# A change to a kernel

A Trainium2 kernel in Tile for eight cores. Each change is traced through the code before it is run; then its result is given, and at the end why.

## The inputs

From the reference program:

~~~python
kernel_name = 'mk_prb_d2_jaxref_r8_26be14'
~~~

The reference program's inputs, by name, type and shape, before any split over the cores:

~~~text
L0_attn_x: bfloat16 [32, 256, 128]
L0_attn_Wq: bfloat16 [128, 128]
L0_attn_bq: bfloat16 [128]
L0_attn_Wk: bfloat16 [128, 128]
L0_attn_bk: bfloat16 [128]
L0_attn_Wv: bfloat16 [128, 128]
L0_attn_bv: bfloat16 [128]
L0_attn_Wo: bfloat16 [128, 128]
L0_attn_bo: bfloat16 [128]
L0_ffn_gate_w: bfloat16 [8, 128]
L0_ffn_wg: bfloat16 [8, 128, 176]
L0_ffn_wu: bfloat16 [8, 128, 176]
L0_ffn_wd: bfloat16 [8, 176, 128]
L0_ffn_swg: bfloat16 [128, 352]
L0_ffn_swu: bfloat16 [128, 352]
L0_ffn_swd: bfloat16 [352, 128]
L1_attn_Wq: bfloat16 [128, 128]
L1_attn_bq: bfloat16 [128]
L1_attn_Wk: bfloat16 [128, 128]
L1_attn_bk: bfloat16 [128]
L1_attn_Wv: bfloat16 [128, 128]
L1_attn_bv: bfloat16 [128]
L1_attn_Wu: bfloat16 [128, 128]
L1_attn_bu: bfloat16 [128]
L1_attn_Wo: bfloat16 [128, 128]
L1_attn_bo: bfloat16 [128]
L1_attn_scale: bfloat16 [128]
L1_ffn_w_router: bfloat16 [8, 128]
L1_ffn_w1: bfloat16 [8, 128, 512]
L1_ffn_b1: bfloat16 [8, 512]
L1_ffn_w2: bfloat16 [8, 512, 128]
L1_ffn_b2: bfloat16 [8, 128]
~~~

## The kernel

This version passes the check below. Lines that stand in the diff are not repeated here, as marked.

~~~python
import numpy as np
import concourse.tile as tile
import concourse.bass as bass
from concourse import mybir
AF = mybir.ActivationFunctionType
ALU = mybir.AluOpType
BF = mybir.dt.bfloat16
F32 = mybir.dt.float32
U32 = mybir.dt.uint32
PSUM = bass.MemoryType.PSUM
ENG = mybir.EngineType
def input_shard_spec():
    return {"L0_attn_x": (("core_a", "core_b", "hbm"), None, None)}
def kernel(tc, ins, outs):
    nc = tc.nc
    NI0, NI1 = 11, 32
    H = 512
# ... lines 18 to 24 stand in the diff
    def ff(name):
        return psf.tile([128, H], F32, name=name, tag="ff")
    def ff4(name):
# ... lines 28 to 33 stand in the diff
                          0.5 * (ii[:, None] <= ii[None, :]), np.tile(np.arange(8), (128, 1))], axis=1).astype(np.float32)
    tb = const.tile([128, 520], BF, name="tb")
    tab_d = nc.inline_tensor(tab, name="tab_d")
    nc.gpsimd.dma_start(out=tb[:, 0:128], in_=tab_d[:, 0:128])
    ident, bd8, bd16, tri, iota8 = tb[:, 0:128], tb[:, 128:256], tb[:, 256:384], tb[:, 384:512], tb[:, 512:520]
    xrows = ins["L0_attn_x"].rearrange("b s c -> (b s) c")
    x_sb = [const.tile([128, 4, 128], BF, name="x_sb%d" % h) for h in range(2)]
    for h in range(2):
        nc.sync.dma_start(out=x_sb[h][:].rearrange("p (b u) c -> p b (u c)", b=2), in_=xrows[h * H:(h + 1) * H, :].rearrange("(b p u) c -> p b (u c)", b=2, u=2))
    w0n = const.tile([128, 4, 128], BF, name="w0n")
    for j, n in enumerate(("Wk", "Wv", "Wq", "Wo")):
        nc.sync.dma_start(out=w0n[:, j, :], in_=ins["L0_attn_" + n][:, :])
    grw = const.tile([16, 128], BF, name="grw")
    nc.sync.dma_start(out=grw[0:8, :], in_=ins["L0_ffn_gate_w"][:, :])
    nc.sync.dma_start(out=grw[8:16, :], in_=ins["L1_ffn_w_router"][:, :])
    cb = const.tile([128, 5], F32, name="cb")
    kvb = const.tile([2, 2, 256], BF, name="kvb")
    nc.vector.memset(kvb[:, :, 0:128], 1.0)
    nc.vector.memset(kvb[:, :, 128:256], 0.0)
    def col(j, n):
        nc.gpsimd.dma_start(out=cb[:, j:j + 1], in_=ins[n][:].unsqueeze(1))
    def rowbc(name):
        t = const.tile([1, 4, 128], BF, name=name + "_r")
        nc.gpsimd.dma_start(out=t[:], in_=ins[name][:].unsqueeze(0).unsqueeze(0).broadcast_to([1, 4, 128]))
        return t
    col(0, "L0_attn_bq")
    nc.gpsimd.dma_start(out=kvb[0:1, :, 0:128], in_=ins["L0_attn_bk"][:].unsqueeze(0).unsqueeze(0).broadcast_to([1, 2, 128]))
    nc.gpsimd.dma_start(out=kvb[0:1, :, 128:256], in_=ins["L0_attn_bv"][:].unsqueeze(0).unsqueeze(0).broadcast_to([1, 2, 128]))
    bo0 = rowbc("L0_attn_bo")
    nc.gpsimd.dma_start(out=tb[:, 128:520], in_=tab_d[:, 128:520])
    col(1, "L1_attn_bq")
    col(2, "L1_attn_bk")
    col(3, "L1_attn_scale")
    swg = const.tile([128, 352], BF, name="swg")
    swu = const.tile([128, 352], BF, name="swu")
    swd = const.tile([128, 3, 128], BF, name="swd")
    wg = const.tile([128, 8 * 176], BF, name="wg")
    wu = const.tile([128, 8 * 176], BF, name="wu")
    wd = const.tile([128, NI0, 128], BF, name="wd")
    nc.sync.dma_start(out=swg[:], in_=ins["L0_ffn_swg"][:, :])
    nc.sync.dma_start(out=swu[:], in_=ins["L0_ffn_swu"][:, :])
    nc.sync.dma_start(out=swd[:, 0:2, :], in_=ins["L0_ffn_swd"][0:256, :].rearrange("(k p) h -> p k h", p=128))
    nc.sync.dma_start(out=swd[0:96, 2, :], in_=ins["L0_ffn_swd"][256:352, :])
    nc.sync.dma_start(out=wg[:].rearrange("c (e i) -> c e i", e=8), in_=ins["L0_ffn_wg"].rearrange("e c i -> c e i"))
    nc.sync.dma_start(out=wu[:].rearrange("c (e i) -> c e i", e=8), in_=ins["L0_ffn_wu"].rearrange("e c i -> c e i"))
    nc.sync.dma_start(out=wd[:], in_=ins["L0_ffn_wd"].rearrange("e (j i) h -> (e j) i h", i=NI0))
    w1n = const.tile([128, 5, 128], BF, name="w1n")
    for j, n in enumerate(("Wq", "Wk", "Wv", "Wu", "Wo")):
        nc.sync.dma_start(out=w1n[:, j, :], in_=ins["L1_attn_" + n][:, :])
    w1 = const.tile([128, 8 * 512], BF, name="w1")
    nc.sync.dma_start(out=w1[:].rearrange("c (e d) -> c e d", e=8), in_=ins["L1_ffn_w1"].rearrange("e c d -> c e d"))
    w2 = const.tile([128, NI1, 128], BF, name="w2")
    nc.sync.dma_start(out=w2[:], in_=ins["L1_ffn_w2"].rearrange("e (j i) c -> (e j) i c", i=NI1))
    bv1 = rowbc("L1_attn_bv")
    bo1 = rowbc("L1_attn_bo")
    bu1 = const.tile([1, 128], BF, name="bu1")
    nc.gpsimd.dma_start(out=bu1[:], in_=ins["L1_attn_bu"][:].unsqueeze(0))
    b1 = const.tile([128, NI1], BF, name="b1")
    nc.gpsimd.dma_start(out=b1[:], in_=ins["L1_ffn_b1"].rearrange("e (j i) -> (e j) i", i=NI1))
    b2 = const.tile([128, 128], BF, name="b2")
    nc.vector.memset(b2[:], 0.0)
    nc.gpsimd.dma_start(out=b2[:].rearrange("(e j) c -> e j c", j=16)[:, 0, :], in_=ins["L1_ffn_b2"][:, :])
    ones = const.tile([2, H], BF, name="ones")
    nc.vector.memset(ones[:], 1.0)
    eps_ln = const.tile([128, 1], F32, name="eps_ln")
    nc.vector.memset(eps_ln[:], 1e-5)
    expo = const.tile([128, 8], F32, name="expo")
    nc.vector.memset(expo[:, 0:4], -0.5)
# ... lines 102 to 189 stand in the diff
    nc.vector.bn_aggr(out=gmv[:], in_=gst[:])
    gc = work.tile([16, 128], F32, name="gc")
    nc.vector.tensor_scalar(out=gc[:], in0=grw[:], scalar1=gmv[:, 0:1], scalar2=None, op0=ALU.subtract)
# ... lines 193 to 341 stand in the diff
            mm(p[:, t, :], xmT[h][:, tl(t)], wv1, False, t == 3)
        tv = wk2.tile([128, 4, 128], BF, name="tv")
        nc.scalar.activation(tv[:], p[:], AF.Tanh, scale=0.5)
        v1 = work.tile([128, 4, 128], BF, name="v1_%d" % h)
        nc.vector.scalar_tensor_tensor(out=v1[:], in0=tv[:], scalar=1.0, in1=p[:], op0=ALU.add, op1=ALU.mult)
        yield
        p = at("up1")
        mm(p[:], bu1[:], ones[0:1, :], True, False)
        mm(p[:], wu1, xmT[h][:], False, True)
        tu = wk2.tile([128, H], BF, name="tu")
        nc.scalar.activation(tu[:], p[:], AF.Tanh, scale=0.5)
        u1 = work.tile([128, H], BF, name="u1_%d" % h)
        nc.vector.scalar_tensor_tensor(out=u1[:], in0=tu[:], scalar=1.0, in1=p[:], op0=ALU.add, op1=ALU.mult)
        yield "route"
        p = at("kTp", (128, 2, 128), BF)
        for b in range(2):
            nc.tensor.transpose(p[:, b, :], k1[:, tl(2 * b)], ident)
        kk = wk2.tile([128, 2, 128], BF, name="kk")
        nc.vector.tensor_copy(kk[:], p[:])
        yield
        p = at("sp", (128, 2, 128))
        for b in range(2):
            mm(p[:, b, :], kk[:, b, :], v1[:, 2 * b, :], True, True)
        s1 = wk2.tile([128, 2, 128], BF, name="s1")
        nc.vector.tensor_tensor(out=s1[:], in0=p[:], in1=bd16.unsqueeze(1).broadcast_to([128, 2, 128]), op=ALU.mult)
        yield
        en = [None] * 4
        def energy(t, g):
            p = at("ep", (128, 4, 128))
            mm(p[:], k1[:, tl(t)], qx[h][:, 4 * g:4 * g + 4, tl(t)], True, True)
            if g == 0:
                en[t] = wk2.tile([128, 8, 128], BF, name="en")
            nc.vector.tensor_tensor(out=en[t][:, 4 * g:4 * g + 4, :], in0=p[:], in1=tri.unsqueeze(1).broadcast_to([128, 4, 128]), op=ALU.mult)
        osb = work.tile([128, 4, 128], F32, name="osb%d" % h)
        ss = work.tile([128, 4], F32, name="ss%d" % h)
        def values(t):
            op = at("op", (128, 128))
            odd = t % 2 == 1
            if odd:
                mm(op[:], q1[:, tl(t)], s1[:, t // 2, :], True, False)
            for e in range(8):
                es = slice(16 * e, 16 * e + 16)
                mm(op[:, es], en[t][:, e, :], v1[:, t, es], not odd, (not odd) or e == 7)
            nc.vector.tensor_copy(osb[:, t, :], op[:])
            sq = hp.tile([128, 128], BF, name="sq")
            nc.scalar.activation(sq[:], op[:], AF.Square, accum_out=ss[:, t:t + 1])
# ... lines 388 to 400 stand in the diff
        yield
        yield
        yield
        nc.vector.tensor_scalar(out=ri[:], in0=ri[:], scalar1=1e-8, scalar2=None, op0=ALU.add)
        nc.vector.reciprocal(ri[:], ri[:])
        on = wk2.tile([128, 4, 128], BF, name="on")
# ... lines 407 to 443 stand in the diff
        every = work.tile([128, 8, H], BF, name="every%d" % h)
        with tc.collective(replica_groups=[list(range(8))], shared_outs=[every[:]], sems=1) as cc:
            (recv,) = cc.sems
            cc.remote_dma_broadcast_einops(every[:], ob[:].rearrange("p t c -> p (t c)"), remote_sem=recv, repeat="R p f -> S p R f")
            cc.wait_inc(recv, 16, acquire=[every[:]])
# ... lines 449 to 510 stand in the diff
~~~

## The check

Each version is built for the chip and then run in the instruction-level simulator with its race detector on. The run must end, and the outputs must be finite and agree with the reference within bounds. A version can fail by a data race, a semaphore race, a deadlock, NaN or inf, wrong values, a read of memory that it has not written, or a refusal by the build. The simulator fills memory that was never written with NaN and refuses most reads of bytes that still belong to an earlier tile. Tile gives a tile its slot at its first write; tiles of one tag take their slots in the order in which the code first writes them, while other ready work may be reordered; a deadlock over slots is found when the kernel is built.

## Change 1, to the kernel above

~~~diff
--- before.py
+++ after.py
@@ -18,7 +18,7 @@
     const = tc.alloc_tile_pool(name="const", bufs=1)
     work = tc.alloc_tile_pool(name="work", bufs=1)
     wk2 = tc.alloc_tile_pool(name="wk2", bufs=2)
-    hp = tc.alloc_tile_pool(name="hp", bufs=4)
+    hp = tc.alloc_tile_pool(name="hp", bufs=12)
     psy = tc.alloc_tile_pool(name="psy", bufs=1, space=PSUM)
     psf = tc.alloc_tile_pool(name="psf", bufs=4, space=PSUM)
     psa = tc.alloc_tile_pool(name="psa", bufs=2, space=PSUM)
@@ -28,6 +28,8 @@
         return psf.tile([128, H], BF, name=name, tag="ff")
     def at(name, shape=(128, H), dt=F32):
         return psa.tile(list(shape), dt, name=name, tag="at")
+    order = tc.manual_schedule(engines={ENG.Activation, ENG.PE, ENG.DVE, ENG.Pool})
+    order.__enter__()
     nc.scalar.preload_act_table_set("natural_log_exp_and_others")
     ii = np.arange(128)
     tab = np.concatenate([np.eye(128), ii[:, None] // 8 == ii[None, :] // 8, 0.5 * (ii[:, None] // 16 == ii[None, :] // 16),
@@ -102,88 +104,118 @@
     nc.vector.memset(expo[:, 4:8], 0.5)
     neg1 = const.tile([128, 1], F32, name="neg1")
     nc.vector.memset(neg1[:], -1.0)
-    y0, y1, x1, wb0, wb1, xnT, xmT = [None] * 2, [None] * 2, [None] * 2, [None] * 2, [None] * 2, [None] * 2, [None] * 2
-    xm_, q0, mo, lg0 = [None] * 2, [None] * 2, [None] * 2, [None] * 2
-    last_act = [None]
+    y0, y1, x1, wb1, xnT, xmT, q0 = ([None] * 2 for _ in range(7))
     def mm(out, lhsT, rhs, start, stop):
         nc.tensor.matmul(out, lhsT, rhs, start=start, stop=stop)
-    def st2(t, base=0):
-        o = base + (t // 2) * 256 + t % 2
+    def st2(t):
+        o = (t // 2) * 256 + t % 2
         return slice(o, o + 255, 2)
     def tl(t):
         return slice(t * 128, (t + 1) * 128)
-    def stats(src, mv, n=4):
-        st = wk2.tile([128, n, 6], F32, name="st")
-        for t in range(n):
+    def stats(src, mv):
+        st = wk2.tile([128, 4, 6], F32, name="st")
+        for t in range(4):
             nc.vector.bn_stats(out=st[:, t, :], in_=src[:, t, :])
-        for t in range(n):
+        for t in range(4):
             nc.vector.bn_aggr(out=mv[:, t, :], in_=st[:, t, :])
-    def normalise(src, xn, mv, rs, eng=nc.vector):
-        for t in range(4):
-            eng.tensor_scalar(out=xn[:, t, :], in0=src[:, t, :], scalar1=mv[:, t, 0:1], scalar2=rs[:, t:t + 1], op0=ALU.subtract, op1=ALU.mult)
-    def transpose4(src, name):
-        p = at(name, (128, H), BF)
+    def normalise(src, xn, mv, rs):
+        for t in range(4):
+            nc.vector.tensor_scalar(out=xn[:, t, :], in0=src[:, t, :], scalar1=mv[:, t, 0:1], scalar2=rs[:, t:t + 1], op0=ALU.subtract, op1=ALU.mult)
+    def transpose4(src, p):
         for t in range(4):
             nc.tensor.transpose(p[:, tl(t)], src[:, t, :], ident)
         return p
-    def router(lg, pre):
-        mx = wk2.tile([128, 4, 8], F32, name=pre + "mx")
-        ix = wk2.tile([128, 4, 8], U32, name=pre + "ix")
-        for t in range(4):
+    def route1(lg, pre, n):
+        mx = wk2.tile([128, n, 8], F32, name=pre + "mx")
+        ix = wk2.tile([128, n, 8], U32, name=pre + "ix")
+        for t in range(n):
             nc.vector.max(out=mx[:, t, :], in_=lg[:, t, :])
-        for t in range(4):
+        for t in range(n):
             nc.vector.max_index(out=ix[:, t, :], in_max=mx[:, t, :], in_values=lg[:, t, :])
-        d = wk2.tile([128, 4], F32, name=pre + "d")
+        d = wk2.tile([128, n], F32, name=pre + "d")
         nc.vector.tensor_tensor(out=d[:], in0=mx[:, :, 1], in1=mx[:, :, 0], op=ALU.subtract)
-        th = wk2.tile([128, 4], F32, name=pre + "th")
+        th = wk2.tile([128, n], F32, name=pre + "th")
         nc.scalar.activation(th[:], d[:], AF.Tanh, scale=0.5)
-        fx = wk2.tile([128, 4, 2], F32, name=pre + "fx")
+        fx = wk2.tile([128, n, 2], F32, name=pre + "fx")
         nc.vector.tensor_copy(fx[:], ix[:, :, 0:2])
-        oh = [wk2.tile([128, 4, 8], F32, name=pre + "oh%d" % k) for k in range(2)]
+        oh = wk2.tile([128, 2, n, 8], F32, name=pre + "oh")
         for k in range(2):
-            nc.vector.tensor_tensor(out=oh[k][:], in0=iota8.unsqueeze(1).broadcast_to([128, 4, 8]), in1=fx[:, :, k:k + 1].broadcast_to([128, 4, 8]), op=ALU.is_equal)
-        yield
-        w = wk2.tile([128, 2, 4], F32, name=pre + "w")
+            nc.vector.tensor_tensor(out=oh[:, k], in0=iota8.unsqueeze(1).broadcast_to([128, n, 8]), in1=fx[:, :, k:k + 1].broadcast_to([128, n, 8]), op=ALU.is_equal)
+        return th, oh
+    def route2(th, oh, pre, n):
+        w = wk2.tile([128, 2, n], F32, name=pre + "w")
         nc.vector.tensor_scalar(out=w[:, 0, :], in0=th[:], scalar1=-0.5, scalar2=0.5, op0=ALU.mult, op1=ALU.add)
         nc.vector.tensor_scalar(out=w[:, 1, :], in0=th[:], scalar1=0.5, scalar2=0.5, op0=ALU.mult, op1=ALU.add)
-        den = wk2.tile([128, 4], F32, name=pre + "den")
+        den = wk2.tile([128, n], F32, name=pre + "den")
         nc.vector.scalar_tensor_tensor(out=den[:], in0=w[:, 0, :], scalar=1e-20, in1=w[:, 1, :], op0=ALU.add, op1=ALU.add)
         nc.vector.reciprocal(den[:], den[:])
-        nc.vector.tensor_tensor(out=w[:], in0=w[:], in1=den[:].unsqueeze(1).broadcast_to([128, 2, 4]), op=ALU.mult)
-        ws = wk2.tile([128, 4, 8], F32, name=pre + "ws")
+        nc.vector.tensor_tensor(out=w[:], in0=w[:], in1=den[:].unsqueeze(1).broadcast_to([128, 2, n]), op=ALU.mult)
         for k in range(2):
-            nc.vector.tensor_tensor(out=oh[k][:], in0=oh[k][:], in1=w[:, k, :].unsqueeze(2).broadcast_to([128, 4, 8]), op=ALU.mult)
-        nc.vector.tensor_tensor(out=ws[:], in0=oh[0][:], in1=oh[1][:], op=ALU.add)
-        wr = wk2.tile([128, 4, 8, 16], BF, name=pre + "wr")
-        nc.vector.tensor_copy(wr[:].rearrange("p t e j -> p (t e) j"), ws[:].rearrange("p t e -> p (t e)").unsqueeze(2).broadcast_to([128, 32, 16]))
-        yield
+            nc.vector.tensor_tensor(out=oh[:, k], in0=oh[:, k], in1=w[:, k, :].unsqueeze(2).broadcast_to([128, n, 8]), op=ALU.mult)
+        ws = wk2.tile([128, n, 8], BF, name=pre + "ws")
+        nc.vector.tensor_tensor(out=ws[:], in0=oh[:, 0], in1=oh[:, 1], op=ALU.add)
+        wr = wk2.tile([128, n, 8, 16], BF, name=pre + "wr")
+        nc.vector.tensor_copy(wr[:].rearrange("p t e j -> p (t e) j"), ws[:].rearrange("p t e -> p (t e)").unsqueeze(2).broadcast_to([128, n * 8, 16]))
+        return wr
+    def route3(wr, pre, h=0):
         p = at(pre + "wbp")
         for t in range(4):
-            mm(p[:, tl(t)], wr[:, t, :, :].rearrange("p e j -> p (e j)"), ident, True, True)
+            mm(p[:, tl(t)], wr[:, 4 * h + t, :, :].rearrange("p e j -> p (e j)"), ident, True, True)
         wb = work.tile([128, H], BF, name=pre + "wb", bufs=2)
         nc.scalar.activation(wb[:], p[:], AF.Copy)
         return wb
     mv0 = [work.tile([128, 4, 2], F32, name="mv0_%d" % h) for h in range(2)]
     rs0 = [work.tile([128, 4], F32, name="rs0_%d" % h) for h in range(2)]
     xn = [work.tile([128, 4, 128], BF, name="xn%d" % h) for h in range(2)]
-    warm = ff("warm")
-    for _ in range(6):
-        mm(warm[:], ones[:, 0:128], ones[:], True, True)
+    y0[1] = psy.tile([128, 4, 128], F32, name="y0_1", tag="y1")
+    y0[0] = psy.tile([128, 4, 128], F32, name="y0_0", tag="y0")
+    def warm(n):
+        for _ in range(n):
+            mm(y0[1][:], ones[:, 0:128], ones[:], True, True)
+    warm(6)
+    w0 = const.tile([128, 512], BF, name="w0")
+    wkv0, wq0, wo0 = w0[:, 0:256], w0[:, 256:384], w0[:, 384:512]
+    p = at("w0T", (128, H), BF)
+    for j in range(3):
+        nc.tensor.transpose(p[:, tl(j)], w0n[:, j, :], ident)
+    warm(2)
     for h in range(2):
         stats(x_sb[h], mv0[h])
+    for h in range(2):
         nc.scalar.activation(rs0[h][:], mv0[h][:, :, 1], AF.Ln, bias=eps_ln[:])
         nc.scalar.activation(rs0[h][:], rs0[h][:], AF.Exp, scale=-0.5)
+        if h == 0:
+            nc.scalar.activation(w0[:, 0:384], p[:, 0:384], AF.Copy)
         normalise(x_sb[h], xn[h], mv0[h], rs0[h])
-    p = ff4("w0T")
-    for j in range(4):
-        nc.tensor.transpose(p[:, tl(j)], w0n[:, j, :], ident)
-    w0 = const.tile([128, 512], BF, name="w0")
-    nc.scalar.activation(w0[:], p[:], AF.Copy)
-    wkv0, wq0, wo0 = w0[:, 0:256], w0[:, 256:384], w0[:, 384:512]
+        xnT[h] = work.tile([128, H], BF, name="xnT%d" % h)
+        px = transpose4(xn[h], at("xnTp", (128, H), BF))
+        nc.vector.tensor_copy(xnT[h][:], px[:])
+        warm(1 - h)
+    qe, ke, kt, vt, qp, kvp = ([None] * 2 for _ in range(6))
+    nc.vector.tensor_scalar(out=cb[:, 4:5], in0=cb[:, 0:1], scalar1=1.0, scalar2=None, op0=ALU.add)
     for h in range(2):
-        p = transpose4(xn[h], "xnTp")
-        xnT[h] = work.tile([128, H], BF, name="xnT%d" % h)
-        nc.vector.tensor_copy(xnT[h][:], p[:])
+        take = ff if h == 0 else at
+        qe[h] = work.tile([128, H], BF, name="qe%d" % h)
+        ke[h] = work.tile([128, 4, 128], BF, name="ke%d" % h)
+        kt[h] = work.tile([128, 4, 128], BF, name="kt%d" % h)
+        vt[h] = work.tile([128, 4, 128], BF, name="vt%d" % h)
+        q0[h] = work.tile([128, H], BF, name="q0_%d" % h)
+        qp[h] = take("qp")
+        mm(qp[h][:], wq0, xnT[h][:], True, True)
+        nc.scalar.activation(qe[h][:], qp[h][:], AF.Exp, bias=cb[:, 0:1])
+        nc.vector.tensor_scalar(out=qe[h][:], in0=qe[h][:], scalar1=1.0, scalar2=None, op0=ALU.min)
+        nc.vector.scalar_tensor_tensor(out=q0[h][:], in0=qp[h][:], scalar=cb[:, 4:5], in1=qe[h][:], op0=ALU.add, op1=ALU.max)
+        for u in range(2):
+            kvp = take("kvp") if (h, u) != (1, 1) else ff("kvp")
+            us = slice(2 * u, 2 * u + 2)
+            mm(kvp[:], ones[:, 0:128], kvb[:], True, False)
+            for k in range(2):
+                mm(kvp[:, 256 * k:256 * k + 256], xnT[h][:, tl(2 * u + k)], wkv0, False, k == 1)
+            v3 = kvp[:].rearrange("p (t f) -> p t f", t=2)
+            nc.scalar.activation(ke[h][:, us, :], v3[:, :, 0:128], AF.Exp, bias=neg1[:])
+            nc.scalar.activation(vt[h][:, us, :], v3[:, :, 128:256], AF.Copy)
+            nc.vector.scalar_tensor_tensor(out=kt[h][:, us, :], in0=ke[h][:, us, :], scalar=1.0, in1=v3[:, :, 0:128], op0=ALU.min, op1=ALU.max)
+    nc.scalar.preload_act_table_set("silu_and_others")
     gst = work.tile([16, 6], F32, name="gst")
     gmv = work.tile([16, 2], F32, name="gmv")
     nc.vector.bn_stats(out=gst[:], in_=grw[:])
@@ -193,149 +225,125 @@
     ghl = work.tile([16, 2, 128], BF, name="ghl")
     nc.vector.tensor_copy(ghl[:, 0, :], gc[:])
     nc.vector.tensor_tensor(out=ghl[:, 1, :], in0=gc[:], in1=ghl[:, 0, :], op=ALU.subtract)
-    gps = at("gps", (128, 48), BF)
-    nc.tensor.transpose(gps[:, 0:16], ghl[:, 0, :], tb[0:16, 0:16])
-    nc.tensor.transpose(gps[:, 16:32], ghl[:, 1, :], tb[0:16, 0:16])
-    nc.tensor.transpose(gps[:, 32:48], grw[:], tb[0:16, 0:16])
     gT = const.tile([128, 48], BF, name="gT")
-    nc.vector.tensor_copy(gT[:], gps[:])
-    def front0(h):
-        qp = ff("qp")
-        mm(qp[:], wq0, xnT[h][:], True, True)
-        kvp = [ff("kvp%d" % u) for u in range(2)]
-        for u in range(2):
-            mm(kvp[u][:], ones[:, 0:128], kvb[:], True, False)
-            for k in range(2):
-                mm(kvp[u][:, 256 * k:256 * k + 256], xnT[h][:, tl(2 * u + k)], wkv0, False, k == 1)
-        qe = wk2.tile([128, H], BF, name="qe")
-        nc.scalar.activation(qe[:], qp[:], AF.Exp, bias=cb[:, 0:1])
-        ke = wk2.tile([128, 4, 128], BF, name="ke")
-        kt = work.tile([128, 4, 128], BF, name="kt%d" % h)
-        vt = work.tile([128, 4, 128], BF, name="vt%d" % h)
-        for u in range(2):
-            v3 = kvp[u][:].rearrange("p (t f) -> p t f", t=2)
-            last_act[0] = nc.scalar.activation(ke[:, 2 * u:2 * u + 2, :], v3[:, :, 0:128], AF.Exp, bias=neg1[:]).ins
-        nc.vector.tensor_scalar(out=qe[:], in0=qe[:], scalar1=1.0, scalar2=None, op0=ALU.min)
-        q0[h] = work.tile([128, H], BF, name="q0_%d" % h)
-        nc.vector.scalar_tensor_tensor(out=q0[h][:], in0=qp[:], scalar=cb[:, 4:5], in1=qe[:], op0=ALU.add, op1=ALU.max)
-        for u in range(2):
-            v3 = kvp[u][:].rearrange("p (t f) -> p t f", t=2)
-            us = slice(2 * u, 2 * u + 2)
-            nc.vector.scalar_tensor_tensor(out=kt[:, us, :], in0=ke[:, us, :], scalar=1.0, in1=v3[:, :, 0:128], op0=ALU.min, op1=ALU.max)
-            nc.scalar.activation(vt[:, us, :], v3[:, :, 128:256], AF.Copy)
-        p = transpose4(x_sb[h], "xTp")
-        xT = work.tile([128, H], BF, name="xT%d" % h)
-        nc.scalar.activation(xT[:], p[:], AF.Copy)
-        lp = at("lp", (128, 4, 8))
-        for t in range(4):
-            mm(lp[:, t, :], xT[:, tl(t)], gT[:, 0:8], True, False)
-            mm(lp[:, t, :], xT[:, tl(t)], gT[:, 16:24], False, True)
-        lg0[h] = work.tile([128, 4, 8], F32, name="lg0_%d" % h)
-        nc.vector.tensor_tensor(out=lg0[h][:], in0=lp[:], in1=rs0[h][:].unsqueeze(2).broadcast_to([128, 4, 8]), op=ALU.mult)
-        y0[h] = psy.tile([128, 4, 128], F32, name="y0_%d" % h, tag="y%d" % h)
+    lg0 = work.tile([128, 8, 8], F32, name="lg0")
+    xT = work.tile([128, 2, H], BF, name="xT")
+    qx = [const.tile([128, 8, H], BF, name="qx%d" % h) for h in range(2)]
+    nc.gpsimd.memset(qx[0][:], 0.0)
+    w1T = const.tile([128, 512], BF, name="w1T")
+    wq1, wk1, wv1, wu1 = (w1T[:, tl(j)] for j in range(4))
+    wo1 = const.tile([128, 128], BF, name="wo1")
+    wb0 = [None] * 2
+    def gate():
+        for h in range(2):
+            px = transpose4(x_sb[h], at("xTp", (128, H), BF))
+            nc.vector.tensor_copy(xT[:, h, :], px[:])
+        yield
+        gps = at("gps", (128, 48), BF)
+        nc.tensor.transpose(gps[:, 0:16], ghl[:, 0, :], tb[0:16, 0:16])
+        nc.tensor.transpose(gps[:, 16:32], ghl[:, 1, :], tb[0:16, 0:16])
+        nc.tensor.transpose(gps[:, 32:48], grw[:], tb[0:16, 0:16])
+        nc.vector.tensor_copy(gT[:], gps[:])
+        yield
+        lp = at("lp", (128, 8, 8))
+        for t in range(8):
+            c = xT[:, t // 4, tl(t % 4)]
+            mm(lp[:, t, :], c, gT[:, 0:8], True, False)
+            mm(lp[:, t, :], c, gT[:, 16:24], False, True)
+        for h in range(2):
+            nc.vector.tensor_tensor(out=lg0[:, 4 * h:4 * h + 4, :], in0=lp[:, 4 * h:4 * h + 4, :], in1=rs0[h][:].unsqueeze(2).broadcast_to([128, 4, 8]), op=ALU.mult)
+        th, oh = route1(lg0, "r0", 8)
+        yield
+        wr = route2(th, oh, "r0", 8)
+        yield
+        for h in range(2):
+            wb0[h] = route3(wr, "r0", h)
+        yield
+    def open0(h):
         mm(y0[h][:], ident, x_sb[h][:], True, False)
         mm(y0[h][:], ones[0:1, 0:128], bo0[:], False, False)
-        return kt, vt
-    def attn0(h, kt, vt):
+    def attn0(h):
         p = at("kvT", (128, 2, 128))
         for b in range(2):
             for u in range(2):
-                mm(p[:, b, :], vt[:, 2 * b + u, :], kt[:, 2 * b + u, :], u == 0, u == 1)
+                mm(p[:, b, :], vt[h][:, 2 * b + u, :], kt[h][:, 2 * b + u, :], u == 0, u == 1)
         kvm = wk2.tile([128, 2, 128], BF, name="kvm")
         nc.vector.tensor_tensor(out=kvm[:], in0=p[:], in1=bd8.unsqueeze(1).broadcast_to([128, 2, 128]), op=ALU.mult)
-        r = router(lg0[h], "r0")
-        next(r)
         yield
         p = at("mp", (128, 2, 128))
         for b in range(2):
             mm(p[:, b, :], kvm[:, b, :], wo0, True, True)
         mo = wk2.tile([128, 2, 128], BF, name="mo")
         nc.scalar.activation(mo[:], p[:], AF.Copy)
-        next(r)
-        yield
-        try:
-            next(r)
-        except StopIteration as e:
-            wb0[h] = e.value
+        yield
         for t in range(4):
             mm(y0[h][:, t, :], q0[h][:, tl(t)], mo[:, t // 2, :], False, False)
         yield
-    def ffn0(h, pool_share):
-        seq = [11, 12, 13] + list(range(NI0))
-        pend = []
-        def down(last):
-            i, m, hh, w = pend.pop(0)
-            for t in range(4):
-                mm(y0[h][:, t, :], hh[0:m, tl(t)], w, False, last and t == 3)
-        for n, i in enumerate(seq):
-            if i < NI0:
-                m = 128
-                lw, uw, dw = wg[:, i::NI0], wu[:, i::NI0], wd[:, i, :]
-            else:
-                k = i - NI0
-                m = 128 if k < 2 else 96
-                lw, uw, dw = swg[:, k * 128:k * 128 + m], swu[:, k * 128:k * 128 + m], swd[0:m, k, :]
-            gp, up = ff("gp"), ff("up")
-            mm(gp[0:m, :], lw, xnT[h][:], True, True)
-            mm(up[0:m, :], uw, xnT[h][:], True, True)
-            sg = hp.tile([128, H], BF, name="sg")
-            last_act[0] = nc.scalar.activation(sg[0:m, :], gp[0:m, :], AF.Silu).ins
-            hu = hp.tile([128, H], BF, name="hu")
-            nc.vector.tensor_tensor(out=hu[0:m, :], in0=up[0:m, :], in1=sg[0:m, :], op=ALU.mult)
-            if i < NI0:
-                hh = hp.tile([128, H], BF, name="hh")
-                eng = nc.gpsimd if (i * pool_share) % 8 < pool_share else nc.vector
-                eng.tensor_tensor(out=hh[:], in0=hu[:], in1=wb0[h][:], op=ALU.mult)
-            else:
-                hh = hu
-            if len(pend) == 2:
-                down(False)
-            pend.append((i, m, hh, dw))
-            yield
-        down(False)
-        yield
-        down(True)
-        yield
-    def elu(w, b, h, name):
-        p = at(name + "p")
-        mm(p[:], w, xmT[h][:], True, True)
-        e = wk2.tile([128, H], BF, name=name + "e")
-        last_act[0] = nc.scalar.activation(e[:], p[:], AF.Exp, bias=b).ins
-        nc.vector.tensor_scalar(out=e[:], in0=e[:], scalar1=1.0, scalar2=-1.0, op0=ALU.min, op1=ALU.add)
-        o = work.tile([128, H], BF, name=name + "%d" % h)
-        nc.vector.scalar_tensor_tensor(out=o[:], in0=p[:], scalar=b, in1=e[:], op0=ALU.add, op1=ALU.max)
-        return o
+    def weights0():
+        p = at("woT0", (128, 128), BF)
+        nc.tensor.transpose(p[:], w0n[:, 3, :], ident)
+        nc.scalar.activation(wo0, p[:], AF.Copy)
+        yield
+    def weights1():
+        p = at("w1T", (128, H), BF)
+        transpose4(w1n, p)
+        nc.scalar.activation(w1T[:], p[:], AF.Copy)
+        yield
+        p = at("woT", (128, 128), BF)
+        nc.tensor.transpose(p[:], w1n[:, 4, :], ident)
+        nc.vector.tensor_scalar(out=wo1[:], in0=p[:], scalar1=cb[:, 3:4], scalar2=0.5, op0=ALU.mult, op1=ALU.mult)
+        yield
     def attn1(h):
         x1[h] = work.tile([128, 4, 128], F32, name="x1_%d" % h)
         nc.scalar.activation(x1[h][:], y0[h][:], AF.Copy)
         mv = work.tile([128, 4, 2], F32, name="mv1_%d" % h)
         rs = work.tile([128, 4], F32, name="rs1_%d" % h)
+        yield
         stats(x1[h], mv)
         nc.vector.tensor_scalar(out=rs[:], in0=mv[:, :, 1], scalar1=1e-5, scalar2=None, op0=ALU.add)
         nc.gpsimd.tensor_tensor(out=rs[:], in0=rs[:], in1=expo[:, 0:4], op=ALU.pow)
+        y1[h] = psy.tile([128, 4, 128], F32, name="y1_%d" % h, tag="y%d" % h)
+        mm(y1[h][:], ones[0:1, 0:128], bo1[:], True, False)
         yield
         yield
         xm = work.tile([128, 4, 128], BF, name="xm%d" % h)
         normalise(x1[h], xm, mv, rs)
         yield
-        p = transpose4(xm, "xmTp")
+        p = transpose4(xm, at("xmTp", (128, H), BF))
         xmT[h] = work.tile([128, H], BF, name="xmT%d" % h)
-        nc.vector.tensor_copy(xmT[h][:].rearrange("c (b p u) -> c b u p", b=2, u=2), p[:].rearrange("c (b u p) -> c b u p", b=2, u=2))
-        yield
-        y1[h] = psy.tile([128, 4, 128], F32, name="y1_%d" % h, tag="y%d" % h)
-        mm(y1[h][:], ones[0:1, 0:128], bo1[:], True, False)
-        yield "norm"
-        q1 = elu(wq1, cb[:, 1:2], h, "q1")
-        for e in range(8):
-            nc.sync.dma_start(out=qx[h][16 * e:16 * e + 16, e, :], in_=q1[16 * e:16 * e + 16, :])
-        k1 = elu(wk1, cb[:, 2:3], h, "k1")
-        yield "exp"
+        xo, xi = xmT[h][:].rearrange("c (b p u) -> c b u p", b=2, u=2), p[:].rearrange("c (b u p) -> c b u p", b=2, u=2)
+        if h == 0:
+            nc.scalar.activation(xo, xi, AF.Copy)
+        else:
+            nc.vector.tensor_copy(xo, xi)
+        yield
         lp = at("lp1", (128, 4, 8))
         for t in range(4):
             mm(lp[:, t, :], xmT[h][:, tl(t)], gT[:, 40:48], True, True)
         lg = wk2.tile([128, 4, 8], F32, name="lg1")
         nc.vector.tensor_copy(lg[:], lp[:])
-        wb1[h] = yield from router(lg, "r1")
+        th, oh = route1(lg, "r1", 4)
+        yield
+        pq = [at("qk%d" % j) for j in range(2)]
+        for j, w in enumerate((wq1, wk1)):
+            mm(pq[j][:], w, xmT[h][:], True, True)
+        wr = route2(th, oh, "r1", 4)
+        yield
+        nc.scalar.preload_act_table_set("exp_and_others")
+        ee = [wk2.tile([128, H], BF, name="ee%d" % j) for j in range(2)]
+        for j in range(2):
+            nc.scalar.activation(ee[j][:], pq[j][:], AF.Exp, bias=cb[:, 1 + j:2 + j])
+        nc.scalar.preload_act_table_set("gelu_and_others" if h else "silu_and_others")
+        qk = [work.tile([128, H], BF, name="qk%d_%d" % (j, h)) for j in range(2)]
+        for j in range(2):
+            nc.vector.tensor_scalar(out=ee[j][:], in0=ee[j][:], scalar1=1.0, scalar2=-1.0, op0=ALU.min, op1=ALU.add)
+            nc.vector.scalar_tensor_tensor(out=qk[j][:], in0=pq[j][:], scalar=cb[:, 1 + j:2 + j], in1=ee[j][:], op0=ALU.add, op1=ALU.max)
+            if j == 0:
+                for e in range(8):
+                    nc.sync.dma_start(out=qx[h][16 * e:16 * e + 16, e, :], in_=qk[0][16 * e:16 * e + 16, :])
+        q1, k1 = qk
+        yield
+        wb1[h] = route3(wr, "r1")
         p = at("vp", (128, 4, 128))
         mm(p[:], ones[0:1, 0:128], bv1[:], True, False)
         for t in range(4):
@@ -388,13 +396,13 @@
         for t in range(4):
             energy(t, 0)
             yield
+            if t > 0:
+                values(t - 1)
             energy(t, 1)
             yield
-            if t > 0:
-                values(t - 1)
-                yield
         yield
         values(3)
+        yield
         ri = work.tile([128, 4], F32, name="ri%d" % h)
         nc.vector.tensor_scalar(out=ri[:], in0=ss[:], scalar1=1.0 / 128.0, scalar2=None, op0=ALU.mult)
         nc.gpsimd.tensor_tensor(out=ri[:], in0=ri[:], in1=expo[:, 4:8], op=ALU.pow)
@@ -407,37 +415,54 @@
         for t in range(4):
             nc.vector.tensor_scalar(out=on[:, t, :], in0=osb[:, t, :], scalar1=ri[:, t:t + 1], scalar2=None, op0=ALU.mult)
         yield
-        p = transpose4(on, "otp")
+        p = transpose4(on, at("otp", (128, H), BF))
         g1 = wk2.tile([128, H], BF, name="g1")
         nc.vector.tensor_tensor(out=g1[:], in0=p[:], in1=u1[:], op=ALU.mult)
         yield
-        yield "pre"
         for t in range(4):
             mm(y1[h][:, t, :], wb1[h][:, st2(t)], b2[:], False, False)
-        for t in range(4):
             mm(y1[h][:, t, :], g1[:, st2(t)], wo1[:], False, False)
         yield
-    def ffn1(h, pool_share):
-        pend = []
-        def down(last):
-            i, hh = pend.pop(0)
+    def chunk0(h, n):
+        i = n - 3
+        if i >= 0:
+            m = 128
+            lw, uw, dw = wg[:, i::NI0], wu[:, i::NI0], wd[:, i, :]
+        else:
+            m = 128 if n < 2 else 96
+            lw, uw, dw = swg[:, n * 128:n * 128 + m], swu[:, n * 128:n * 128 + m], swd[0:m, n, :]
+        gp, up = ff("gp"), ff("up")
+        mm(gp[0:m, :], lw, xnT[h][:], True, True)
+        mm(up[0:m, :], uw, xnT[h][:], True, True)
+        sg = hp.tile([128, H], BF, name="sg")
+        nc.scalar.activation(sg[0:m, :], gp[0:m, :], AF.Silu)
+        hu = hp.tile([128, H], BF, name="hu")
+        if i >= 0:
+            nc.vector.tensor_tensor(out=hu[:], in0=up[:], in1=sg[:], op=ALU.mult)
+            hh = hp.tile([128, H], BF, name="hh")
+            eng = nc.vector if i >= NI0 - 2 or (h == 0 and i % 3 == 1) else nc.gpsimd
+            eng.tensor_tensor(out=hh[:], in0=hu[:], in1=wb0[h][:], op=ALU.mult)
+        else:
+            us = hp.tile([128, H], BF, name="us")
+            nc.scalar.activation(us[0:m, :], up[0:m, :], AF.Copy)
+            nc.gpsimd.tensor_tensor(out=hu[0:m, :], in0=us[0:m, :], in1=sg[0:m, :], op=ALU.mult)
+            hh = hu
+        def down():
             for t in range(4):
-                mm(y1[h][:, t, :], hh[:, st2(t)], w2[:, i, :], False, last and t == 3)
-        for i in range(NI1):
-            up = ff("up2")
-            mm(up[:], w1[:, i::NI1], xmT[h][:], True, True)
-            sg = hp.tile([128, H], BF, name="sg")
-            last_act[0] = nc.scalar.activation(sg[:], up[:], AF.Gelu, bias=b1[:, i:i + 1]).ins
-            hh = hp.tile([128, H], BF, name="hh")
-            eng = nc.gpsimd if (i * pool_share) % 8 < pool_share else nc.vector
-            eng.tensor_tensor(out=hh[:], in0=sg[:], in1=wb1[h][:], op=ALU.mult)
-            if len(pend) == 2:
-                down(False)
-            pend.append((i, hh))
-            yield
-        down(False)
-        down(True)
-        yield
+                mm(y0[h][:, t, :], hh[0:m, tl(t)], dw, False, n == 13 and t == 3)
+        return down
+    def chunk1(h, i):
+        up = ff("up2")
+        mm(up[:], w1[:, i::NI1], xmT[h][:], True, True)
+        sg = hp.tile([128, H], BF, name="sg")
+        nc.scalar.activation(sg[:], up[:], AF.Gelu, bias=b1[:, i:i + 1])
+        hh = hp.tile([128, H], BF, name="hh")
+        eng = nc.gpsimd if i % 2 == 0 and i < NI1 - 2 else nc.vector
+        eng.tensor_tensor(out=hh[:], in0=sg[:], in1=wb1[h][:], op=ALU.mult)
+        def down():
+            for t in range(4):
+                mm(y1[h][:, t, :], hh[:, st2(t)], w2[:, i, :], False, i == NI1 - 1 and t == 3)
+        return down
     def finish(h):
         ob = work.tile([128, 4, 128], BF, name="ob%d" % h)
         nc.vector.tensor_tensor(out=ob[:], in0=y1[h][:], in1=x1[h][:], op=ALU.add)
@@ -449,62 +474,37 @@
         orows = outs[0].rearrange("b s c -> (b s) c").rearrange("(r h b p u) c -> h b p r (u c)", r=8, h=2, b=2, u=2)
         for b in range(2):
             nc.sync.dma_start(out=orows[h, b], in_=every[:, :, 256 * b:256 * b + 256])
-    def run(gen, mark=None):
-        for m in gen:
-            if mark is not None and m == mark:
-                return
-    def adv(gen, n):
-        for _ in range(n):
-            next(gen)
-    nc.vector.tensor_scalar(out=cb[:, 4:5], in0=cb[:, 0:1], scalar1=1.0, scalar2=None, op0=ALU.add)
-    kv_a = front0(0)
-    kv_b = front0(1)
-    qx = [const.tile([128, 8, H], BF, name="qx%d" % h) for h in range(2)]
-    for h in range(2):
-        nc.gpsimd.memset(qx[h][:], 0.0)
+    def late(h):
+        finish(h)
+        yield
+    def gelus():
+        nc.scalar.preload_act_table_set("gelu_and_others")
+        nc.gpsimd.memset(qx[1][:], 0.0)
+        yield
+    main = [(chunk0, h, n) for h in range(2) for n in range(14)] + [(chunk1, h, i) for h in range(2) for i in range(NI1)]
+    lag = [3] * 28 + [6] * 64
     a0, a1 = attn1(0), attn1(1)
-    w1T = const.tile([128, 512], BF, name="w1T")
-    wq1, wk1, wv1, wu1 = (w1T[:, tl(j)] for j in range(4))
-    wo1 = const.tile([128, 128], BF, name="wo1")
-    with tc.issue_after(last_act[0]):
-        nc.scalar.preload_act_table_set("silu_and_others")
-        run(attn0(0, *kv_a))
-        run(ffn0(0, 4))
-        run(attn0(1, *kv_b))
-        p = at("w1T", (128, H), BF)
-        for j in range(4):
-            nc.tensor.transpose(p[:, tl(j)], w1n[:, j, :], ident)
-        nc.scalar.activation(w1T[:], p[:], AF.Copy)
-        p = at("woT", (128, 128), BF)
-        nc.tensor.transpose(p[:], w1n[:, 4, :], ident)
-        nc.vector.tensor_scalar(out=wo1[:], in0=p[:], scalar1=cb[:, 3:4], scalar2=0.5, op0=ALU.mult, op1=ALU.mult)
-        run(a0, "norm")
-        f = ffn0(1, 8)
-        adv(f, 8)
-    with tc.issue_after(last_act[0]):
-        run(a0, "exp")
-    kexp = last_act[0]
-    run(a0, "route")
-    with tc.issue_after(kexp):
-        run(f)
-    run(a1, "norm")
-    g = ffn1(0, 3)
-    with tc.issue_after(last_act[0]):
-        adv(g, 10)
-    with tc.issue_after(last_act[0]):
-        run(a1, "exp")
-    kexp = last_act[0]
-    run(a1, "route")
-    with tc.issue_after(kexp):
-        adv(g, 10)
-        run(a0)
-        run(g)
-    finish(0)
-    g = ffn1(1, 2)
-    with tc.issue_after(last_act[0]):
-        adv(g, 14)
-        run(a1)
-        run(g)
+    gt = gate()
+    next(gt)
+    next(weights0())
+    next(gt)
+    open0(0)
+    open0(1)
+    side = [(0, 3, gt), (3, 6, attn0(0)), (6, 9, attn0(1)), (9, 11, weights1()), (17, 27, a0), (27, 32, a0),
+            (31, 41, a1), (41, 60, a0), (60, 92, a1), (66, 67, late(0))]
+    pend = []
+    for n, (f, h, i) in enumerate(main):
+        if n == 28:
+            next(gelus())
+        pend.append((n, f(h, i)))
+        for first, last, g in side:
+            if first <= n < last:
+                next(g, None)
+        while pend and n - pend[0][0] >= lag[pend[0][0]]:
+            pend.pop(0)[1]()
+    for _, d in pend:
+        d()
     finish(1)
+    order.__exit__(None, None, None)
     for p in (psa, psf, psy, hp, wk2, work, const):
         p.release()
~~~

### Trace

1. The hunks in order.
 - Pools: `hp` goes from 4 to 12 slots per tag.
 - `tc.manual_schedule` over ACT, PE, DVE and Pool is entered by hand.
 - Helpers: `router` splits into `route1/2/3`, `oh` becomes one tile, and `ws` becomes bf16.
 - Front: `y0` tiles are first written by `warm`, the w0 transpose is split, and q/k/v tiles use `ff` or `at`.
 - Gate and weight work become generators, and `attn1` gets new steps.
 - `values(t-1)` now comes before `energy(t, 1)`.
 - `ffn0/ffn1` become `chunk0/chunk1` returning `down` closures.
 - The driver becomes `main`, `side`, `lag`, `pend`; `issue_after` goes.

2. SBUF, since `hp` triples: does it fit about 208 KiB?
 - `hp`: tags sg, hu, hh, us at 12 × 1024 give 49,152; sq at 12 × 256 gives 3,072; total 52,224.
 - `const`: w1 and w2 16,384; qx 16,384; wg, wu, wd 8,448; the rest about 16,100; total about 57,300.
 - `work`: two `every` 16,384; five q/k/v pairs 10,240; xn and xnT 4,096; xT 2,048; four wb 4,096; x1, qk, osb 4,096 each; xm, xmT, v1, u1, ob 2,048 each; the small ones about 1,900; total about 61,300.
 - `wk2`, both slots: about 31,000, of which r0 tiles 6,850, ee, tv, tu 8,192, en 4,096.
 - The sum is about 201,800 B, some 11 KB below the limit. It fits.

3. PSUM: psy has two tags of one bank, psf 4, psa 2, which makes 8. `y0[1]` is first written by `mm(y0[1][:], ones[:, 0:128], ones[:], True, True)`. Does that residue reach the result? `open0` issues `mm(y0[h][:], ident, x_sb[h][:], True, False)`, whose start clears the written-bits of the bank (the Trainium skill's PSUM page) and overwrites all 512 columns. It does not.

4. Slots under fixed order. With four engines kept in code order, the code read serially is itself a feasible schedule, unless a tile is first written before the last access to the tile whose slot it needs. Tag `at` (2 slots): w0T stays live across the first trip. xnTp for h=0 is the second tile. xnTp for h=1 is the third and needs w0T's slot. Its last read, `nc.scalar.activation(w0[:, 0:384], p[:, 0:384], AF.Copy)`, stands in trip h=0. It closes. Columns 384:512 of that tile are neither written nor read.

5. q/k/v front: h=0 takes three `ff` tiles. h=1 takes `at` for qp and the first kvp, then `ff` for (1,1), the fourth. Each is fully read before the next but one. Then xTp, xTp, woT0, gps, lp, wbp, wbp, kvT, mp, w1T, woT are each written and drained inside one generator step.

6. The one pair live across a yield is `pq = [at("qk%d" % j) for j in range(2)]`, written in one step and read in the next. Can another generator take an `at` slot between them? Counting the steps of `attn1`: 1 x1; 2 stats and y1; 3 empty; 4 normalise; 5 xmT; 6 lp1; 7 pq; 8 exp; 9 wb1 and v1; 10 u1; 11 kk; 12 s1; 13 to 20 energies; 21 empty; 22 values(3); 23 ri; 24, 25 empty; 26 on; 27 g1; 28 y1.
 - a0 runs steps 1–10 at n=17..26, 11–15 at n=27..31, and 16–28 at n=41..53. Its pair spans n=23,24, where only a0 is on the side list.
 - a1 runs steps 1–10 at n=31..40 and 11–28 at n=60..77. Its pair spans n=37,38, in the gap of a0.
 - Chunks use only `ff`. No slot cycle arises.

7. `ff`: `chunk0` allocates gp and up, drained by silu and by hu (or the us copy) in that chunk's own code. `chunk1` has one per trip. Closed.

8. `y` banks: y1[0] takes tag y0 at n=18. The last `down` of chunk 13 has lag 3, so it runs at n=16; `x1[0]` reads at n=17. For h=1: chunk 27's down at n=30, x1 at n=31, y1[1] at n=32. Side work at n precedes downs at n, and 16<17, 30<31 hold.

9. Does each chunk find its operands in Python and in data?
 - wb0: gate has five steps; two `next(gt)` before the loop and n=0,1,2 finish them. The first user is chunk 3 (`i >= 0`) at n=3.
 - wo0: `next(weights0())` precedes attn0's use at n=4.
 - w1T and wo1: n=9,10, before a0.
 - xmT[0] at n=21 and wb1[0] at n=25, both before chunk1 at n=28. xmT[1] at n=35 and wb1[1] at n=39, both before n=60.
 - qx[1] is zeroed by `gelus()` at n=28; its DMAs come at n=38. qx[0] is zeroed before the loop and filled at n=24. The memory dependence orders memset, DMA and the energy read at steps 13 onward.

10. Completeness of sums: y0[0] gets attn0(0) at n=5 and y0[1] gets attn0(1) at n=8, both before their last downs. The shared chunks are n=0..2 and `i = n - 3` runs 0..10, so all 14 are added, with stop at n==13. y1[0]: a0 ends at n=53, chunk 59 has lag 6 and lands at n=65, `late(0)` is n=66. y1[1]: a1 ends at n=77, and leftover downs drain before `finish(1)`. `next(g, None)` absorbs surplus calls.

11. SBUF rotation: `en` has two slots. Order: energy(0,0), (0,1), (1,0), values(0), (1,1), (2,0). en[2] needs en[0], already consumed by values(0). values(t-1) needs both halves of en[t-1], done a trip earlier. a0 pauses with en[0], en[1] live between n=31 and 41; a1's first en is n=62. hh under lag 6 needs about 7 slots of 12.

12. Operand legality.
 - Pool's new product reads `us` and `sg`, both SBUF; `us` is copied from PSUM by ACT, as the Trainium skill's PSUM page requires, GpSimd having no PSUM path. Rows 0:m match throughout, m=96 included.
 - The lg0, kt and g1 ops each have one PSUM input.
 - `xo` by ACT writes bf16 to SBUF.
 - `ws` in bf16 adds two masked terms, of which at most one is nonzero, and `wr` was bf16 anyway, so rounding is the same.

13. Router indices: lp is [128,8,8], `rs0[h]` scales rows 4h..4h+3, and `wr[:, 4 * h + t]` picks them back. `gT[:, 0:8]`, `16:24`, `40:48` match the gps layout, written at the second `next(gt)` and before lp.

14. Activation sets: silu is preloaded after the front exps, exp around step 8, then silu (h=0) or gelu (h=1), and gelu at n=28. Tanh at n=36 follows gelu. The Trainium skill's ScalarE page says a load is put before each activation that needs one, so a misplaced preload costs time.

15. Collective: `finish(0)` now sits among the chunks and its wait may hold an in-order engine. The send of `ob` precedes that wait on every core and all cores run the same order, so no core waits on something placed behind its own wait. Which engine carries the ready signal is not shown.

16. Weighing: no fault found. Riskiest are the pq pair across a yield, closed by the `side` ranges (a1 at 31–41, a0 resuming at 41), and y1's reuse of the y0 bank, closed by lag 3 against starts at 17 and 31. What remains uncertain is how the manual order meets the collective and about 11 KB of SBUF room. The forecast is a pass.

Verdict before the run: it passes the check (chance of passing: 85 in 100).

### Result

The version passed the check.

## Why change 1 passed

A near version deadlocked:

~~~text
concourse.bass_interp.DeadlockException: Deadlock detected!
Tile y1_1_1030 (needed by I-1031, InstMatmult from kernel.py::109) is waiting for a slot of tag 'y1' of pool 'psy' (bufs=1); all of that tag's slots are held by y0_1_194.
If the tiles on a line above must be live at the same time, raise bufs= for their tag or give some of them another tag.
Core 0, ins I-1032, InstMatmult from kernel.py::109 deadlocked waiting for instruction I-1031, InstMatmult from kernel.py::109 to start in instruction I-1032
Core 0, ins I-1033, InstMatmult from kernel.py::109 deadlocked waiting for instruction I-1032, InstMatmult from kernel.py::109 to start in instruction I-1033
[cut]
~~~

From that version to this one:

~~~diff
--- before.py
+++ after.py
@@ -497,11 +497,11 @@
         if n == 28:
             next(gelus())
-        pend.append(f(h, i))
+        pend.append((n, f(h, i)))
         for first, last, g in side:
             if first <= n < last:
                 next(g, None)
-        while len(pend) > lag[n]:
-            pend.pop(0)()
-    for d in pend:
+        while pend and n - pend[0][0] >= lag[pend[0][0]]:
+            pend.pop(0)[1]()
+    for _, d in pend:
         d()
     finish(1)
~~~

The place most easily broken is tag `y1` of pool `psy`, which has one slot. `y1[1]` takes the bank of `y0[1]`, so every write and read of `y0[1]` must be finished before `mm(y1[h][:], ones[0:1, 0:128], bo1[:], True, False)` can run. The code fixes that order: a1's first step, which copies `y0[1]` into `x1[1]`, runs at n=31, and its second, which first writes `y1[1]`, at n=32.

`n - pend[0][0] >= lag[pend[0][0]]` judges a chunk by its own lag. Chunk 27 has lag 3, so its `down`, the last into `y0[1]`, is issued at n=30.

The near version tested `len(pend) > lag[n]`, the lag of the current trip. At n=28 that limit rises from 3 to 6. Chunks 25, 26 and 27 are then pending, and nothing is popped until the list holds seven at n=31. The three downs come at n=31, 32 and 33, each after that trip's side work. Under `manual_schedule`, the first write of `y1[1]` thus stands on PE ahead of the matmuls of downs 26 and 27, which still need `y0[1]`. The message names the holder: "all of that tag's slots are held by y0_1_194", with `y1_1_1030` waiting. It then lists I-1032 and I-1033, matmuls that wait behind I-1031; in the code the calls of `mm` that follow that first write are those of down 26.

The one-slot rule comes from the code and the message.

The trace in hindsight. The forecast was right. Step 8 decided it, by placing chunk 27's down at n=30 before 31 and 32; it did not say that the lag is read from the popped chunk, which is what the near version lacked. Step 15 is false in "its wait may hold an in-order engine": by default `cc.wait_inc` executes nothing and holds no engine. This core's later reads and writes of `every` wait for the count. Step 15 left open which engine carries the ready signal, and step 4 assumed that the manual order follows the code. Step 1 is wrong that the `y0` tiles are first written by `warm`: it writes only `y0[1]`, and `y0[0]` is first written in `open0`. The result settles, for this build and simulation, the doubts of step 16 about SBUF room and about the manual order meeting the collective. It says nothing about a chip.

To carry over. Under `manual_schedule`, when deferred writes into a one-slot PSUM tag are drained by a lag that changes between phases, trace the trips around the change: the last deferred write must be issued before the next tile's first write.
